# A change to a kernel

A Trainium2 kernel in raw Bass. Each change is traced through the code before it is run; then its result is given, and at the end why.

## The inputs

From the reference program:

~~~python
kernel_name = 'mk_cond_seq_d1_seqx_r4_e2ad25'
~~~

The reference program's inputs, by name, type and shape:

~~~text
x: float32 [2, 1024, 256]
itok_B_34_63: int32 [2]
fside_Bx16xSxS_0: float32 [2, 16, 1024, 1024]
mask_Bx1xSxS_bk0: bool [2, 1, 1024, 1024]
L0_cond_W_ada: float32 [256, 512]
L0_cond_b_ada: float32 [512]
L0_cond_Wq: float32 [256, 256]
L0_cond_bq: float32 [256]
L0_cond_Wk: float32 [256, 256]
L0_cond_bk: float32 [256]
L0_cond_Wv: float32 [256, 256]
L0_cond_bv: float32 [256]
L0_cond_Wo: float32 [256, 256]
L0_cond_bo: float32 [256]
L0_cond_W1: float32 [256, 1024]
L0_cond_b1: float32 [1024]
L0_cond_W2: float32 [1024, 256]
L0_cond_b2: float32 [256]
L0_cond_g2: float32 [256]
L0_cond_beta2: float32 [256]
~~~

## The kernel

This version passes the check below. Parts that the changes do not touch are left out, as marked.

~~~python
import math
from contextlib import ExitStack
import numpy as np
import concourse.bass as bass
from concourse import mybir
P = 128
B, S, D, H, F = 2, 1024, 256, 16, 1024
HD = D // H
U = B * H
T = S // P
DC = D // P
FC = F // P
GT = 4
GN = GT * P
NG = S // GN
# ... lines 16 to 19 left out
QUADS = 4
QW = S // QUADS
# ... lines 22 to 27 left out
EPS = 1e-5
MASKED = -3.0e38
NO_KEY = 1.5e38
# ... lines 31 to 37 stand in the diff
TWO_PI_3 = 2 * math.pi - TWO_PI_1 - TWO_PI_2
PI_BELOW = 3.1415925
F32 = mybir.dt.float32
# ... lines 41 to 46 left out
def layer_kernel(nc, a, out):
    q_parts = nc.dram_tensor("q_parts", (U, PARTS, HD, S), BF16, kind="Internal").ap()
    k_parts = nc.dram_tensor("k_parts", (U, PARTS, HD, S), BF16, kind="Internal").ap()
    x1_dram = nc.dram_tensor("x1_dram", (B, S, D), F32, kind="Internal").ap()
    ctx = ExitStack()
    with ctx:
        def sb(name, shape, dt=F32):
            return ctx.enter_context(nc.sbuf_tensor(name, shape, dt))
        def sem(name):
            return ctx.enter_context(nc.semaphore(name))
# ... lines 57 to 61 left out
        def as_row(name, n):
            return a[name].rearrange("(o n) -> o n", o=1).broadcast_to([P, n])
        def as_columns(name):
            return a[name].rearrange("(c p) -> p c", p=P)
# ... lines 66 to 68 left out
        def early_sb(name, shape, dt=F32):
            return early.enter_context(nc.sbuf_tensor(name, shape, dt))
        ident, ident_bf = sb("ident", [P, P]), sb("ident_bf", [P, P], BF16)
        v_all = sb("v_all", [P, U, T, HD])
        ctx_all = sb("ctx_all", [P, B, T, D])
        q_st = sb("q_st", [P, 2, S], BF16)
        k_st = sb("k_st", [P, 2, S], BF16)
        v_st = sb("v_st", [P, 2, T, VW])
        raw_ctx = sb("raw_ctx", [P, QW])
        neg_max = sb("neg_max", [P, 2, T])
        inv_sum = sb("inv_sum", [P, QW // P, QUADS])
        cols = sb("cols", [P, 2 * FC + 2 * DC])
        t_i, t_bf = sb("t_i", [P, B], I32), sb("t_bf", [P, B], BF16)
        w_o = early_sb("w_o", [P, DC, D])
        w_1 = early_sb("w_1", [P, DC, F])
        w_2 = early_sb("w_2", [P, FC, D])
# ... lines 85 to 90 stand in the diff
        taken = [0]
        def carve(*shape, dt=F32):
            n = int(np.prod(shape)) // {U8: 4, BF16: 2}.get(dt, 1)
# ... lines 94 to 103 left out
        def over(row, n):
            return row.rearrange("p (o k) -> p o k", o=1).broadcast_to([P, n, row.shape[-1]])
        x1 = ctx_all
        mask_u8 = [carve(T, S, dt=U8) for _ in range(B)]
        w_q, w_k, w_v = (carve(DC, D) for _ in range(3))
        w_ada = carve(DC, 2 * D)
        mod = carve(B, 2 * D)
# ... lines 111 to 115 left out
        b_v = carve(D)
        b_ada = carve(2 * D)
        small = carve(32)
        freqs, b_q, b_k, b_qs = small[:, 0:1], small[:, 1:3], small[:, 3:5], small[:, 5:7]
        t_f, t_q, t_hi, t_lo = small[:, 8:10], small[:, 10:12], small[:, 12:14], small[:, 14:16]
        angle, turns, silu, e_neg = small[:, 16:20], small[:, 20:24], small[:, 24:28], small[:, 28:32]
        stats = carve(B, T, 6)
        mean_var = carve(B, T, 2)
# ... lines 124 to 130 stand in the diff
        silu_ready, ada_ready = sem("silu_ready"), sem("ada_ready")
        var_ready, std_ready, x1_ready = sem("var_ready"), sem("std_ready"), sem("x1_ready")
        xT_ready, xT_saved = sem("xT_ready"), sem("xT_saved")
# ... lines 134 to 142 left out
        def load_bias(sp, u, t):
            sp.dma_start(ring[:, t, :], a["bias"][u, t * P:(t + 1) * P, :]).then_inc(bias_in[t], 16)
        def load_stacks(sp, u, parity):
            for src, dst, stack in ((q_parts, q_st, Q_STACK), (k_parts, k_st, K_STACK)):
                for slot, first, end in stack:
                    rows = slice(slot * HD, (slot + end - first) * HD)
                    sp.dma_start(dst[rows, parity, :], src[u, first:end, :, :].rearrange("a d s -> (a d) s"))\
                      .then_inc(stacks_in[parity], 16)
        def stored_parts(groups):
            return 16 * PARTS * groups
        def b_qk(n):
            return (b_qs, b_k)[n // DC][:, n % DC:n % DC + 1]
# ... lines 155 to 161 stand in the diff
        ffn_loads = [
            (w_o[:, :, :], as_chunks("Wo")), (w_1[:, :, :], as_chunks("W1")), (w_2[:, :, :], as_chunks("W2")),
            (b_1, as_columns("b1")),
            (g_2, as_columns("g2")), (beta_2, as_columns("beta2")),
        ]
        def project_v(pe, k):
            for i in range(2):
                pe.wait_ge(v_saved, 2 * k + i + 1)
                for j in range(2):
                    t = 2 * i + j
                    for kc in range(DC):
                        last = nc.tensor.matmul(banks[:, 4 + i, j * D:(j + 1) * D],
# ... lines 174 to 176 left out
        def save_v(dve, k):
            b, g = divmod(k, NG)
            for i in range(2):
                dve.wait_ge(v_ready, 2 * k + i + 1)
                kt = g * GT + 2 * i
                nc.vector.tensor_tensor(
                    v_all[:, b * H:(b + 1) * H, kt:kt + 2, :].rearrange("p h t d -> p t h d"),
                    banks[:, 4 + i, :].rearrange("p (t h d) -> p t h d", t=2, h=H),
                    over(b_v, 2).rearrange("p t (h d) -> p t h d", h=H),
                    ALU.add).then_inc(v_saved, 1)
        block = ctx.enter_context(nc.Block())
        @block.sync
        def _(sp):
            for dst, src in early_loads:
                sp.dma_start(dst, src, allow_slow_non_contiguous=True).then_inc(early_in, 16)
            sp.dma_start(w_ada, as_chunks("W_ada")).then_inc(w_ada_in, 16)
            for b in range(B):
                sp.dma_start(x1[:, b, :, :], a["x"][b, :, :].rearrange("(t p) d -> p t d", p=P))\
                  .then_inc(x_in_ready[b], 16)
                for dst, src in (const_loads if b == 0 else []):
                    sp.dma_start(dst, src, allow_slow_non_contiguous=True).then_inc(consts_in, 16)
            for b in range(B):
                sp.dma_start(mask_u8[b], a["mask"][b, :, :].rearrange("(t p) k -> p t k", p=P))\
# ... lines 200 to 208 stand in the diff
                if k + 1 < B * NG:
                    store_x1(k + 1)
                if k == NG:
                    for s in range(2):
                        for n in range(QK):
                            sp.wait_ge(parts_saved[s][n], stored_parts(NG // 2))
                    load_stacks(sp, 0, 0)
                    load_stacks(sp, 1, 1)
                for n in range(QK):
                    sp.wait_ge(part3_ready[b], QK * g + n + 1)
                    dst = (q_parts, k_parts)[n // DC]
                    first_head = b * H + (n % DC) * (H // DC)
                    for part in range(PARTS):
                        sp.dma_start(dst[first_head:first_head + H // DC, part, :, g * GN:(g + 1) * GN],
                                     qk_parts[k % 2][:, n, part, :]).then_inc(parts_saved[k % 2][n], 16)
        @block.gpsimd
        def _(pool):
# ... lines 226 to 231 left out
            pool.tensor_copy(ident_bf[:, :], ident[:, :]).then_inc(fixed_ready, 1)
            for dst, src in ffn_loads:
                pool.dma_start(dst, src, allow_slow_non_contiguous=True).then_inc(ffn_w_in, 16)
        @block.scalar
        def _(act):
# ... lines 237 to 240 left out
            def deviation(b):
                act.wait_ge(var_ready, b + 1)
                act.activation(rstd[:, b, :], mean_var[:, b, :, 1], ACT.Sqrt).then_inc(std_ready, 1)
# ... lines 244 to 247 left out
            act.activation(w_q, w_q, ACT.Copy, scale=HD ** -0.5).then_inc(w_q_scaled, 1)
            def copy_xT(k):
                act.wait_ge(xT_ready, k + 1)
                for c in range(DC):
                    act.activation(xT[k % 2][:, c, :], banks[:, c, :], ACT.Copy).then_inc(xT_saved, 1)
            def convert_mask(first, end):
                for i in range(first, min(end, T * B)):
                    if i % T == 0:
                        act.wait_ge(mask_in[i // T], 16)
                    act.activation(neg_mask[:, i // T, i % T, :], mask_u8[i // T][:, i % T, :], ACT.Copy,
                                   scale=MASKED).then_inc(mask_done, 1)
            def second_part(k, n):
                m = QK * k + n
                act.wait_ge(residue_ready, 2 + m + 1)
                act.activation(qk_parts[k % 2][:, n, 1, :], residue[m % RESIDUES], ACT.Copy)\
# ... lines 263 to 265 left out
            for k in range(B * NG):
                b, g = divmod(k, NG)
                for n in range(QK):
# ... lines 269 to 271 left out
                    act.activation(qk_parts[k % 2][:, n, 0, :], banks[:, 2 + n % 2, :], ACT.Identity,
# ... lines 273 to 285 left out
        def _(dve):
# ... lines 287 to 291 left out
            dve.sem_inc(residue_ready, 2)
            dve.sem_inc(v_saved, 2)
            dve.sem_inc(shifted, LEAD)
# ... lines 295 to 333 left out
            nc.vector.tensor_scalar(b_qs, b_q, HD ** -0.5, None, ALU.mult).then_inc(b_qs_ready, 1)
            variance(0)
            def modulate(k):
                b, g = divmod(k, NG)
                tiles = range(g * GT, (g + 1) * GT)
                if g == 0:
# ... lines 340 to 342 left out
                    step(nc.vector.tensor_tensor(mod[:, b, :], banks[:, 6 + b, :], b_ada, ALU.add))
                    step(nc.vector.tensor_scalar(mod[:, b, 0:D], mod[:, b, 0:D], 1.0, None, ALU.add))
                for t in tiles:
                    last = nc.vector.scalar_tensor_tensor(
                        x1[:, b, t, :], x1[:, b, t, :], mean_var[:, b, t, 0:1], mod[:, b, 0:D],
                        ALU.subtract, ALU.mult)
                step(last)
                for t in tiles:
                    last = nc.vector.scalar_tensor_tensor(
                        x1[:, b, t, :], x1[:, b, t, :], rstd[:, b, t:t + 1], mod[:, b, D:2 * D],
                        ALU.mult, ALU.add)
                last.then_inc(x1_ready, 1)
            def third_part(k, n):
                m = QK * k + n
                dve.wait_ge(part2_ready, m + 1)
                nc.vector.tensor_tensor(qk_parts[k % 2][:, n, 2, :], residue[m % RESIDUES],
                                        qk_parts[k % 2][:, n, 1, :], ALU.subtract).then_inc(part3_ready[0], 1)
            modulate(0)
            for k in range(B * NG):
                b, g = divmod(k, NG)
# ... lines 363 to 366 left out
                for n in range(QK):
                    m = QK * k + n
                    dve.wait_ge(part1_ready, m + 1)
                    if m >= RESIDUES:
                        b_free, n_free = divmod(m - RESIDUES, QK * NG)
                        dve.wait_ge(part3_ready[b_free], n_free + 1)
                    nc.vector.scalar_tensor_tensor(residue[m % RESIDUES], banks[:, 2 + n % 2, :], b_qk(n),
                                                   qk_parts[k % 2][:, n, 0, :], ALU.add, ALU.subtract)\
# ... lines 375 to 382 left out
        def _(pe):
            pe.sem_inc(xT_saved, DC)
            pe.wait_ge(silu_ready, 1)
            pe.wait_ge(w_ada_in, 16)
            for i in range(B):
                for c in range(DC):
                    last = nc.tensor.matmul(banks[:, 6 + i, :], silu_wide[:, c * B + i, :], w_ada[:, c, :],
# ... lines 390 to 392 left out
            def transpose_x1(k):
                b, g = divmod(k, NG)
                pe.wait_ge(x1_ready, k + 1)
                pe.wait_ge(xT_saved, DC * k + DC)
                for c in range(DC):
                    for i in range(GT):
                        last = nc.tensor.transpose(banks[:, c, i * P:(i + 1) * P],
                                                   x1[:, b, g * GT + i, c * P:(c + 1) * P], ident[:, :])
# ... lines 401 to 404 left out
            for k in range(B * NG):
                for n in range(QK):
                    w, c = (w_q, w_k)[n // DC], n % DC
                    pe.wait_ge(residue_ready, QK * k + n + 1)
                    for kc in range(DC):
                        if n == 0:
                            pe.wait_ge(xT_saved, DC + DC * k + kc + 1)
                        last = nc.tensor.matmul(banks[:, 2 + n % 2, :], w[:, kc, c * P:(c + 1) * P],
# ... lines 413 to 416 left out
                    project_v(pe, k)
        masked = sem("masked")
# ... lines 419 to 425 stand in the diff
        back_ready = sem("back_ready")
        inv_ready, ctx_stored = sem("inv_ready"), sem("ctx_stored")
# ... lines 428 to 436 stand in the diff
            act.activation(raw_ctx[:, :], banks[:, 6, 0:QW], ACT.Copy).then_inc(raw_saved, 1)
        def back(pe, u):
# ... lines 439 to 445 stand in the diff
            dve.wait_ge(back_ready, u + 2)
            nc.vector.reciprocal(inv_sum[:, :, :], out_back[:, :, :, HD]).then_inc(inv_ready, 1)
        def normalise(dve, u):
            dve.wait_ge(inv_ready, u + 1)
            dst = ctx_all[:, bass.ds(u // H, 1), :, bass.ds((u % H) * HD, HD)]\
                .rearrange("p o (j i) d -> p (o i) j d", i=QW // P)
            nc.vector.tensor_tensor(
                dst, out_back[:, :, :, 0:HD],
                inv_sum[:, :, :].rearrange("p i (j o) -> p i j o", o=1)
                .broadcast_to([P, QW // P, QUADS, HD]),
                ALU.mult).then_inc(ctx_stored, 1)
        def transpose_ctx(pe, k):
            b, g = divmod(k, NG)
            for c in range(DC):
                for i in range(GT):
                    last = nc.tensor.transpose(banks[:, DC * g + c, i * P:(i + 1) * P],
                                               ctx_all[:, b, g * GT + i, c * P:(c + 1) * P], ident[:, :])
# ... lines 463 to 469 left out
        def _(sp):
            def head(u, parity, ahead=True):
                for t in range(T):
                    sp.wait_ge(pt_ready[1], T + T * u - T + t + 1)
                    load_bias(sp, u, t)
                    if t == 5 and ahead:
                        sp.wait_ge(scores_ready, T * u)
                        load_stacks(sp, u + 1, 1 - parity)
            for s in range(2):
                for n in range(QK):
                    sp.wait_ge(parts_saved[s][n], stored_parts(NG * B // 2))
            head(1, 1)
            head_pairs(sp, 2, U - 2, head)
            head(U - 2, 0)
            head(U - 1, 1, ahead=False)
        @block.gpsimd
        def _(pool):
            def mask(u, t):
                pool.wait_ge(bias_in[t], 16 * u + 16)
                pool.tensor_tensor(
                    ring[:, t, :], ring[:, t, :],
                    neg_mask[:, bass.ds(u // H, 1), t, :].rearrange("p o k -> p (o k)"),
                    ALU.add).then_inc(masked, 1)
# ... lines 493 to 499 stand in the diff
                pool.wait_ge(part2_ready, m + 1)
                pool.tensor_tensor(qk_parts[k % 2][:, n, 2, :], residue[m % RESIDUES],
                                   qk_parts[k % 2][:, n, 1, :], ALU.subtract).then_inc(part3_ready[1], 1)
# ... lines 503 to 507 left out
            head_pairs(pool, H, U, head)
        @block.vector
        def _(dve):
            def shift(u, parity, t):
# ... lines 512 to 514 left out
                else:
                    in_ring = (masked, len(POOL_MASKED) * u + POOL_MASKED.index(t) + 1)
                wait_apart(dve, (scores_ready, T * u + t + 1), in_ring)
                nc.vector.tensor_tensor_reduce(
                    out=ring[:, t, :], in0=banks[:, s:s + 2, :].rearrange("p b n -> p (b n)"),
                    in1=ring[:, t, :], scale=-1.0, scalar=NO_KEY, op0=ALU.add, op1=ALU.min,
                    accum_out=neg_max[:, parity, t:t + 1]).then_inc(shifted, 1)
            def head(u, parity, normalises=True, ahead=True):
                for t in range(T):
                    if t == 0:
                        dve.wait_ge(pv_done, u + 1)
                    if t + LEAD < T:
# ... lines 527 to 542 stand in the diff
            head(0, 0, normalises=False)
            head(1, 1, normalises=False)
            head_pairs(dve, 2, U - 2, head)
            head(U - 2, 0)
            head(U - 1, 1, ahead=False)
            invert_sums(dve, U - 2)
            normalise(dve, U - 2)
        @block.scalar
        def _(act):
# ... lines 552 to 555 left out
            def head(u, parity, saves=True, ahead=True):
                for t in range(T):
# ... lines 558 to 561 left out
                    if t == 0:
                        act.wait_ge(pv_done, u + 1)
                        if saves:
                            save_raw(act, u - 2)
                    if t == 4:
                        act.activation(
                            v_st[:, parity, :, 0:HD],
                            v_all[:, bass.ds(u, 1), :, :].rearrange("p o t d -> p (o t) d"),
                            ACT.Copy).then_inc(v_staged, 1)
                    for half in range(2 if t in ACT_TILES else 1):
# ... lines 572 to 581 stand in the diff
            head_pairs(act, 2, U - 2, head)
            head(U - 2, 0)
            head(U - 1, 1, ahead=False)
            save_raw(act, U - 2)
        @block.tensor
        def _(pe):
            def scores(u, parity, t, b):
# ... lines 589 to 592 left out
                if t in PE_MASKED:
                    for c in range(S // 512):
                        nc.tensor.matmul(banks[:, s + c, :], ident_bf[:, :],
                                         neg_mask[:, b, t, c * 512:(c + 1) * 512], start=True, stop=False)
                for c in range(S // 512):
                    last = nc.tensor.matmul(banks[:, s + c, :], q_st[:, parity, t * P:(t + 1) * P],
# ... lines 599 to 613 stand in the diff
                                                   ring[:, t, kt * P:(kt + 1) * P], ident[:, :])
# ... lines 615 to 624 stand in the diff
                                            start=(kt == 0), stop=(kt == T - 1))
                if kt == T - 1:
                    last.then_inc(pv_done, 1)
            def head(u, parity, b, ahead=True, before=2):
                for t in range(T):
                    if t + LEAD < T:
# ... lines 631 to 638 stand in the diff
                        values(u - 1, 1 - parity, t)
            pe.sem_inc(pt_ready[1], T)
            pe.sem_inc(pv_done, 2)
            pe.sem_inc(back_ready, 1)
# ... lines 643 to 650 left out
            head(0, 0, 0, before=0)
# ... lines 652 to 654 left out
            head(1, 1, 0, before=1)
            head_pairs(pe, 2, H, lambda u, parity: head(u, parity, 0))
            pe.wait_ge(mask_done, T * B)
# ... lines 658 to 664 stand in the diff
            for k in range(NG):
                transpose_ctx(pe, k)
            for kt in range(T):
                values(U - 1, 1, kt)
        early.close()
        gated_1 = [sb(f"gated_1_{part}", [P, FC, GN], F32R) for part in ("hi", "lo")]
        gated_0_hi = sb("gated_0_hi", [P, FC, GN], F32R)
        w_o_hi, w_o_lo = sb("w_o_hi", [P, DC, D], F32R), sb("w_o_lo", [P, DC, D], F32R)
        w_1_hi, w_2_hi = sb("w_1_hi", [P, DC, F], F32R), sb("w_2_hi", [P, FC, D], F32R)
        w_1_lo, w_2_lo = sb("w_1_lo", [P, DC, F], F32R), sb("w_2_lo", [P, FC, D], F32R)
        hT_1 = [sb(f"hT_1_{part}", [P, NG * DC, GN], F32R) for part in ("hi", "lo")]
        sig = sb("sig", [P, 2, GN])
        unsplit = sb("unsplit", [P, STAGED, GN])
# ... lines 678 to 684 stand in the diff
        hT_hi, hT_lo = zip(hT_0, hT_1)
        ctxT_hi, ctxT_lo = hT_1
        x2 = v_all[:, :, :, :].rearrange("p u t d -> p (u t d)").rearrange("p (b t d) -> p b t d", b=B, t=T)
        xn = ctx_all
        rows_in = sem("rows_in")
        x1_back = [sem(f"x1_back{b}") for b in range(B)]
# ... lines 691 to 697 stand in the diff
        up_ready, sig_ready, gated_ready = sem("up_ready"), sem("sig_ready"), sem("gated_ready")
        gated_hi_ready, gated_split = sem("gated_hi_ready"), sem("gated_split")
        down_ready, x2_biased, y_ready = sem("down_ready"), sem("x2_biased"), sem("y_ready")
        stored, dve_step3, b_1s_ready = sem("stored"), sem("dve_step3"), sem("b_1s_ready")
# ... lines 702 to 707 stand in the diff
            return tensor[:, bass.ds(b, 1), first:first + n, :].rearrange("p o t d -> p (o t) d")
        @block.sync
        def _(sp):
            sp.wait_ge(x1_saved, 16 * NG * B)
            for b in range(B):
                sp.wait_ge(v_staged, H * (b + 1))
                sp.dma_start(x2[:, b, :, :], x1_dram[b, :, :].rearrange("(t p) d -> p t d", p=P))\
# ... lines 715 to 722 stand in the diff
                    sp.dma_start(out[b, g * GN:(g + 1) * GN, :].rearrange("(c p) d -> p c d", p=P),
                                 of_batch(x2, b, g * GT, GT)).then_inc(stored, 16)
# ... lines 725 to 738 stand in the diff
                        pool.wait_ge(gated_hi_ready, FC * NG * b + FC * g + f + 1)
# ... lines 740 to 760 stand in the diff
            act.wait_ge(masked, len(POOL_MASKED) * U)
            act.wait_ge(scores_ready, T * U)
            act.activation(w_o_hi[:, :, :], w_o[:, :, :], ACT.Copy).then_inc(w_hi_ready, 1)
            def copy_ctxT(k):
                act.wait_ge(ctxT_ready, k + 1)
                for c in range(DC):
                    i = DC * (k % NG) + c
                    act.activation(ctxT_hi[:, i, :], banks[:, i, :], ACT.Copy).then_inc(ctxT_hi_ready, 1)
            def deviation_x2(k):
                act.wait_ge(var3_ready, k + 1)
                act.activation(rstd3[:, GT * k:GT * (k + 1)], mean_var3[:, GT * k:GT * (k + 1), 1],
                               ACT.Sqrt).then_inc(std3_ready, 1)
            def normalise_x2(k):
                b = k // NG
                act.wait_ge(shift3_ready, k + 1)
                for t in range(GT * k, GT * (k + 1)):
                    last = act.activation(xn[:, b, t - b * T, :], x2[:, b, t - b * T, :], ACT.Identity,
                                          scale=rstd3[:, t:t + 1], bias=shift3[:, t:t + 1])
                last.then_inc(xn_ready, 1)
            def copy_hT(k):
                act.wait_ge(hT_ready, k + 1)
                for c in range(DC):
                    i = DC * (k % NG) + c
                    if k > 0:
                        act.wait_ge(hT_split, DC * (k - 1) + c + 1)
                    for dst in (unsplit[:, c, :], hT_hi[k // NG][:, i, :]):
                        last = act.activation(dst, banks[:, xn_bank(k, c), :], ACT.Identity,
                                              scale=g_2[:, c:c + 1], bias=beta_2[:, c:c + 1])
                    last.then_inc(hT_saved, 1)
            def split_weight(hi, w):
                act.activation(hi[:, :, :], w[:, :, :], ACT.Copy).then_inc(w_hi_ready, 1)
            def activate(b):
                for n in range(NG * FC + 1):
                    done = FC * NG * b + n
                    if n < NG * FC:
                        act.wait_ge(up_ready, done + 1)
                        act.wait_ge(gated_ready, UP_BANKS + done - 2 + 1)
                        act.activation(sig[:, n % 2, :], banks[:, n % UP_BANKS, :], ACT.Sigmoid, scale=1.702,
                                       bias=b_1s[:, n % FC:n % FC + 1]).then_inc(sig_ready, 1)
                    if n > 0:
                        g, f = divmod(n - 1, FC)
                        act.wait_ge(gated_ready, UP_BANKS + done)
# ... lines 803 to 819 stand in the diff
            copy_hT(1)
            act.wait_ge(b_1s_ready, 1)
            activate(0)
            deviation_x2(2)
            deviation_x2(3)
            normalise_x2(2)
            normalise_x2(3)
            act.activation(sig[:, 0, 0:1], ident[:, 0:1], ACT.Sigmoid)
            act.wait_ge(gated_split, STAGED + NG * FC)
            copy_hT(2)
            copy_hT(3)
            activate(1)
        @block.vector
        def _(dve):
# ... lines 834 to 838 left out
            def split_ctxT(k):
                for c in range(DC):
                    i = DC * (k % NG) + c
                    dve.wait_ge(ctxT_hi_ready, DC * k + c + 1)
                    nc.vector.tensor_tensor(ctxT_lo[:, i, :], banks[:, i, :], ctxT_hi[:, i, :].bitcast(F32),
# ... lines 844 to 854 stand in the diff
                    t = g * GT + 2 * i + c
                    last = nc.vector.bn_stats(stats3[:, b * T + t, :], x2[:, b, t, :])
                step(last)
            def variance_x2(k):
                for t in range(GT * k, GT * (k + 1)):
                    last = nc.vector.bn_aggr(mean_var3[:, t, :], stats3[:, t, :])
                step(last)
                variance = mean_var3[:, GT * k:GT * (k + 1), 1]
                nc.vector.tensor_scalar(variance, variance, EPS, None, ALU.add).then_inc(var3_ready, 1)
            def shift_x2(k):
                dve.wait_ge(std3_ready, k + 1)
                root = rstd3[:, GT * k:GT * (k + 1)]
                step(nc.vector.reciprocal(root, root))
                nc.vector.scalar_tensor_tensor(shift3[:, GT * k:GT * (k + 1)],
                                               mean_var3[:, GT * k:GT * (k + 1), 0], -1.0, root,
                                               ALU.mult, ALU.mult).then_inc(shift3_ready, 1)
            dve.sem_inc(gated_ready, UP_BANKS)
            dve.sem_inc(x2_ready, 4)
            dve.sem_inc(y_ready, 2)
            dve.wait_ge(w_hi_ready, 1)
            nc.vector.tensor_tensor(w_o_lo[:, :, :], w_o[:, :, :], w_o_hi[:, :, :].bitcast(F32), ALU.subtract)\
              .then_inc(w_o_split, 1)
            def split_hT(k):
                for c in range(DC):
                    i = DC * (k % NG) + c
                    dve.wait_ge(hT_saved, DC * k + c + 1)
                    nc.vector.tensor_tensor(hT_lo[k // NG][:, i, :], unsplit[:, c, :],
                                            hT_hi[k // NG][:, i, :].bitcast(F32), ALU.subtract)\
                      .then_inc(hT_split, 1)
            def gate(b, g, late_sums):
                for f in range(FC):
# ... lines 886 to 888 left out
                    nc.vector.scalar_tensor_tensor(unsplit[:, f % STAGED, :], banks[:, f % UP_BANKS, :],
                                                   b_1[:, f:f + 1], sig[:, f % 2, :],
                                                   ALU.add, ALU.mult).then_inc(gated_ready, 1)
                    if f in late_sums:
                        add_proj(NG + g, late_sums.index(f))
            def add_down(b, g):
                dve.wait_ge(x2_biased, NG * b + g + 1)
                for i in range(2):
                    dve.wait_ge(down_ready, 2 * NG * b + 2 * g + i + 1)
                    pair = x2[:, b, g * GT + 2 * i:g * GT + 2 * i + 2, :]
# ... lines 899 to 910 stand in the diff
            for i in range(2):
                add_proj(1, i)
            variance_x2(1)
            split_hT(0)
# ... lines 915 to 921 stand in the diff
            variance_x2(3)
            shift_x2(2)
# ... lines 924 to 928 left out
            dve.wait_ge(hT_split, DC * GROUPS)
# ... lines 930 to 934 left out
        def _(pe):
            def project(k, halves=range(2)):
                g = k % NG
                pe.wait_ge(ctxT_lo_ready, DC * k + DC)
                for i in halves:
                    pe.wait_ge(x2_ready, 2 * k + i + 1)
                    for j in range(2):
                        t = 2 * i + j
# ... lines 943 to 949 stand in the diff
                    last.then_inc(proj_ready, 1)
            def transpose_xn(k):
                b, g = divmod(k, NG)
                pe.wait_ge(xn_ready, k + 1)
                for c in range(DC):
                    for i in range(GT):
                        last = nc.tensor.transpose(banks[:, xn_bank(k, c), i * P:(i + 1) * P],
                                                   xn[:, b, g * GT + i, c * P:(c + 1) * P], ident[:, :])
                last.then_inc(hT_ready, 1)
            def up(b, g, blocks=range(FC)):
                pe.wait_ge(hT_split, DC * NG * b + DC * (g + 1))
                for f in blocks:
                    pe.wait_ge(gated_ready, FC * NG * b + FC * g + f + 1)
                    for n, (left, right) in enumerate(EXACT):
                        for kc in range(DC):
                            last = nc.tensor.matmul(
                                banks[:, f % UP_BANKS, :], (w_1_hi, w_1_lo)[left][:, kc, f * P:(f + 1) * P],
# ... lines 967 to 969 left out
            def down(b, g):
                pe.wait_ge(gated_split, STAGED + FC * NG * b + FC * g + FC)
                for i in range(2):
                    pe.wait_ge(y_ready, 2 * NG * b + 2 * g + i + 1)
                    for j in range(2):
                        t = 2 * i + j
                        for n, (left, right) in enumerate(EXACT):
                            for f in range(FC):
                                last = nc.tensor.matmul(
                                    banks[:, UP_BANKS + i, j * D:(j + 1) * D],
                                    (gated_hi[g], gated_lo[g])[left][:, f, t * P:(t + 1) * P],
                                    (w_2_hi, w_2_lo)[right][:, f, :],
# ... lines 982 to 999 stand in the diff
            transpose_xn(1)
            pe.wait_ge(ctxT_lo_ready, DC * GROUPS)
            up(0, 0, range(2, FC))
            pe.wait_ge(hT_saved, DC * NG)
            project(3)
            up(0, 1)
            pe.wait_ge(w_2_split, 1)
            pe.wait_ge(x2_ready, 4 + 2 * (NG + 1))
# ... lines 1008 to 1017 left out
_INS = {
    "x": "x", "itok": "itok_B_34_63", "bias": "fside_Bx16xSxS_0", "mask": "mask_Bx1xSxS_bk0",
    "W_ada": "L0_cond_W_ada", "b_ada": "L0_cond_b_ada", "Wq": "L0_cond_Wq", "bq": "L0_cond_bq",
    "Wk": "L0_cond_Wk", "bk": "L0_cond_bk", "Wv": "L0_cond_Wv", "bv": "L0_cond_bv", "Wo": "L0_cond_Wo",
    "bo": "L0_cond_bo", "W1": "L0_cond_W1", "b1": "L0_cond_b1", "W2": "L0_cond_W2", "b2": "L0_cond_b2",
    "g2": "L0_cond_g2", "beta2": "L0_cond_beta2",
}
def kernel(**inputs):
# ... lines 1026 to 1028 left out
    arrays["bias"] = arrays["bias"].reshape(U, S, S)
    arrays["mask"] = arrays["mask"].reshape(B, S, S)
    half = D // 2
    arrays["freqs"] = np.exp(np.arange(half, dtype=np.float32) * np.float32(-math.log(10000.0) / (half - 1)))
    arrays["ident"] = np.eye(P, dtype=np.float32)
# ... lines 1034 to 1036 left out
    out = nc.dram_tensor("out_x", (B, S, D), F32, kind="ExternalOutput").ap()
# ... lines 1038 to 1040 left out
~~~

## The check

Each version is built for the chip and then run in the instruction-level simulator with its race detector on. The run must end, and the outputs must be finite and agree with the reference within bounds. A version can fail by a data race, a semaphore race, a deadlock, NaN or inf, wrong values, a read of memory that it has not written, or a refusal by the build. The simulator fills memory that was never written with NaN and refuses most reads of bytes that still belong to an earlier tile.

## Change 1, to the kernel above

~~~diff
--- before.py
+++ after.py
@@ -31,7 +31,9 @@
 PE_MASKED = (6,)
 POOL_MASKED = [t for t in range(T) if t not in PE_MASKED]
 ACT_TILES = (2, 5)
-FAR_TILES = (3, 5, 7)
+PT_BANKS = (4, 5, 7)
+ACT_SAVES = [(t, half) for t in range(T) for half in range(2 if t in ACT_TILES else 1)]
+DVE_SAVES = [(t, 1) for t in range(T) if t not in ACT_TILES]
 MAGIC = 1.5 * 2.0**23
 TWO_PI_1 = 6.28125
 TWO_PI_2 = round((2 * math.pi - TWO_PI_1) * 2**20) / 2**20
@@ -85,6 +87,7 @@
         neg_mask = early_sb("neg_mask", [P, B, T, S], BF16)
         ring = early_sb("ring", [P, T, S])
         big = early_sb("big", [P, 2, T, S])
+        x1_b_o, b_o_row = early_sb("x1_b_o", [P, GT, D]), early_sb("b_o_row", [P, D])
         odd_parts = early_sb("odd_parts", [P, QK, PARTS, GN], BF16)
         banks = ctx.enter_context(nc.psum_tensor("banks", [P, 8, 512], F32))
         big_words = big[:, :, :, :].rearrange("p a t s -> p (a t s)")
@@ -124,7 +127,7 @@
         rstd = carve(B, T)
         consts_in, w_in, ffn_w_in = sem("consts_in"), sem("w_in"), sem("ffn_w_in")
         x_in_ready = [sem(f"x_in_ready{b}") for b in range(B)]
-        x1_saved = sem("x1_saved")
+        x1_b_o_ready, x1_saved = sem("x1_b_o_ready"), sem("x1_saved")
         early_in, w_ada_in = sem("early_in"), sem("w_ada_in")
         mask_in, mask_done = [sem(f"mask_in{b}") for b in range(B)], sem("mask_done")
         angle_ready, sin_ready, en_ready = sem("angle_ready"), sem("sin_ready"), sem("en_ready")
@@ -155,7 +158,7 @@
         early_loads = [(t_i[:, :], as_row("itok", B)), (freqs, a["freqs"].rearrange("(p o) -> p o", o=1))]
         const_loads = [
             (ident[:, :], a["ident"]), (b_ada, as_row("b_ada", 2 * D)), (b_q, as_columns("bq")),
-            (b_k, as_columns("bk")), (b_v, as_row("bv", D)),
+            (b_k, as_columns("bk")), (b_v, as_row("bv", D)), (b_o_row[:, :], as_row("bo", D)),
         ]
         b_1, b_1s = cols[:, 0:FC], cols[:, FC:2 * FC]
         g_2, beta_2 = cols[:, 2 * FC:2 * FC + DC], cols[:, 2 * FC + DC:]
@@ -200,9 +203,9 @@
                   .then_inc(mask_in[b], 16)
             def store_x1(k):
                 b, g = divmod(k, NG)
-                sp.wait_ge(x1_ready, k + 1)
+                sp.wait_ge(x1_b_o_ready, k + 1)
                 sp.dma_start(x1_dram[b, g * GN:(g + 1) * GN, :].rearrange("(c p) d -> p c d", p=P),
-                             x1[:, b, g * GT:(g + 1) * GT, :]).then_inc(x1_saved, 16)
+                             x1_b_o[:, :, :]).then_inc(x1_saved, 16)
             store_x1(0)
             for k in range(B * NG):
                 b, g = divmod(k, NG)
@@ -419,7 +422,7 @@
         scores_ready = sem("scores_ready")
         probs_ready = sem("probs_ready")
         pt_ready = [sem(f"pt_ready{i}") for i in range(2)]
-        pt_saved = [sem(f"pt_saved{i}") for i in range(2)]
+        act_saved, dve_saved = sem("act_saved"), sem("dve_saved")
         v_staged = sem("v_staged")
         pv_done = sem("pv_done")
         raw_saved = sem("raw_saved")
@@ -428,9 +431,18 @@
         pts = [big[:, i, :, :] for i in range(2)]
         HALF = T // 2
         ctxT_ready = sem("ctxT_ready")
-        out_back = banks[:, 7, 0:QW].rearrange("p (i j w) -> p i j w", i=QW // P, j=QUADS)
+        out_back = banks[:, 6, 0:QW].rearrange("p (i j w) -> p i j w", i=QW // P, j=QUADS)
         def pt_bank(half, t):
-            return 4 if half == 0 else 7 if t in FAR_TILES else 5
+            return PT_BANKS[(2 * t + half) % 3]
+        def wait_half_saved(pe, u, t, half):
+            saves, saved = (ACT_SAVES, act_saved) if (t, half) in ACT_SAVES else (DVE_SAVES, dve_saved)
+            pe.wait_ge(saved, len(saves) * (u + 1) + saves.index((t, half)) + 1)
+        def wait_bank_free(pe, u, t, half):
+            if 2 * t + half >= 3:
+                wait_half_saved(pe, u, *divmod(2 * t + half - 3, 2))
+            else:
+                last = max(g for g in range(2 * T) if g % 3 == 2 * t + half)
+                wait_half_saved(pe, u - 1, *divmod(last, 2))
         def save_raw(act, u):
             act.wait_ge(pv_done, u + 3)
             act.wait_ge(back_ready, u + 1)
@@ -439,7 +451,7 @@
             pe.wait_ge(raw_saved, u + 2)
             pe.wait_ge(ctx_stored, u + 1)
             for i in range(QW // P):
-                last = nc.tensor.transpose(banks[:, 7, i * P:(i + 1) * P],
+                last = nc.tensor.transpose(banks[:, 6, i * P:(i + 1) * P],
                                            raw_ctx[:, i * P:(i + 1) * P], ident[:, :])
             last.then_inc(back_ready, 1)
         def invert_sums(dve, u):
@@ -493,7 +505,13 @@
             def head(u, parity):
                 for t in POOL_MASKED:
                     mask(u, t)
-            pool.wait_ge(x1_ready, B * NG)
+            for i in range(B * NG):
+                b, g = divmod(i, NG)
+                pool.wait_ge(x1_ready, i + 1)
+                if i > 0:
+                    pool.wait_ge(x1_saved, 16 * i)
+                pool.tensor_tensor(x1_b_o[:, :, :], x1[:, b, g * GT:(g + 1) * GT, :], over(b_o_row[:, :], GT),
+                                   ALU.add).then_inc(x1_b_o_ready, 1)
             pool.wait_ge(mask_done, T)
             for m in range(QK * NG, QK * NG * B):
                 k, n = divmod(m, QK)
@@ -527,16 +545,18 @@
                         shift(u, parity, t + LEAD)
                     elif ahead:
                         shift(u + 1, 1 - parity, t + LEAD - T)
+                    if t == 0 and normalises:
+                        invert_sums(dve, u - 2)
                     if t not in ACT_TILES:
                         dve.wait_ge(pt_ready[1], T + T * u + t + 1)
                         nc.vector.tensor_copy(pts[parity][:, HALF:T, t * P:(t + 1) * P],
                                               banks[:, pt_bank(1, t), :].rearrange("p (k q) -> p k q", k=HALF))\
-                          .then_inc(pt_saved[1], 1)
-                    if t == 1 and normalises:
-                        invert_sums(dve, u - 2)
+                          .then_inc(dve_saved, 1)
+                    if t == 0 and normalises:
                         normalise(dve, u - 2)
             dve.wait_ge(x1_saved, 16 * NG * B)
             dve.sem_inc(ctx_stored, 1)
+            dve.sem_inc(dve_saved, len(DVE_SAVES))
             for t in range(LEAD):
                 shift(0, 0, t)
             save_v(dve, B * NG - 1)
@@ -572,10 +592,9 @@
                         act.wait_ge(pt_ready[half], T * half + T * u + t + 1)
                         act.activation(pts[parity][:, half * HALF:(half + 1) * HALF, t * P:(t + 1) * P],
                                        banks[:, pt_bank(half, t), :].rearrange("p (k q) -> p k q", k=HALF),
-                                       ACT.Copy).then_inc(pt_saved[half], 1)
+                                       ACT.Copy).then_inc(act_saved, 1)
             act.sem_inc(raw_saved, 1)
-            for i in range(2):
-                act.sem_inc(pt_saved[i], 1)
+            act.sem_inc(act_saved, len(ACT_SAVES))
             exponentials(0, 0, 0)
             head(0, 0, saves=False)
             head(1, 1, saves=False)
@@ -599,15 +618,10 @@
                                             k_st[:, parity, c * 512:(c + 1) * 512],
                                             start=t not in PE_MASKED, stop=True)
                 last.then_inc(scores_ready, 1)
-            def transposes(u, t, normalises):
+            def transposes(u, t):
                 pe.wait_ge(probs_ready, T * u + t + 1)
                 for half in range(2):
-                    if half == 1 and t in FAR_TILES:
-                        pe.wait_ge(pt_saved[half], T * u + t)
-                        if t == FAR_TILES[0] and normalises:
-                            pe.wait_ge(ctx_stored, u)
-                    else:
-                        pe.wait_ge(pt_saved[half], T * u + t + 1)
+                    wait_bank_free(pe, u, t, half)
                     for k in range(HALF):
                         kt = half * HALF + k
                         last = nc.tensor.transpose(banks[:, pt_bank(half, t), k * P:(k + 1) * P],
@@ -615,10 +629,11 @@
                     last.then_inc(pt_ready[half], 1)
             def values(u, parity, kt):
                 if kt == 0:
-                    for half in range(2):
-                        pe.wait_ge(pt_saved[half], T * u + T + 1)
+                    pe.wait_ge(act_saved, len(ACT_SAVES) * (u + 2))
+                    pe.wait_ge(dve_saved, len(DVE_SAVES) * (u + 2))
                     pe.wait_ge(v_staged, u + 1)
                     pe.wait_ge(raw_saved, u + 1)
+                    pe.wait_ge(ctx_stored, u + 1)
                 for j in range(QUADS):
                     last = nc.tensor.matmul(banks[VW * j:VW * (j + 1), 6, 0:QW], v_st[:, parity, kt, :],
                                             pts[parity][:, kt, j * QW:(j + 1) * QW],
@@ -631,8 +646,8 @@
                         scores(u, parity, t + LEAD, b)
                     elif ahead:
                         scores(u + 1, 1 - parity, t + LEAD - T, b)
-                    transposes(u, t, before >= 2)
-                    if t == 1 and before >= 2:
+                    transposes(u, t)
+                    if t == 0 and before >= 2:
                         back(pe, u - 2)
                     if before >= 1 and t % 2:
                         values(u - 1, 1 - parity, t - 1)
@@ -658,7 +673,6 @@
             head_pairs(pe, H, U - 2, lambda u, parity: head(u, parity, 1))
             head(U - 2, 0, 1)
             head(U - 1, 1, 1, ahead=False)
-            pe.wait_ge(pt_saved[1], T * U + 1)
             back(pe, U - 2)
             pe.wait_ge(shifted, LEAD + T * U)
             pe.wait_ge(ctx_stored, 1 + H)
@@ -678,7 +692,7 @@
         hT_0 = [sb(f"hT_0_{part}", [P, NG * DC, GN], F32R) for part in ("hi", "lo")]
         gated_0 = [gated_0_hi, sb("gated_0_lo", [P, FC, GN], F32R)]
         spare = sb("spare", [P, GN])
-        b_o, b_2 = sb("b_o", [P, D])[:, :], sb("b_2", [P, D])[:, :]
+        b_2 = sb("b_2", [P, D])[:, :]
         stats3, mean_var3 = sb("stats3", [P, B * T, 6]), sb("mean_var3", [P, B * T, 2])
         rstd3, shift3 = sb("rstd3", [P, B * T]), sb("shift3", [P, B * T])
         gated_hi, gated_lo = zip(gated_0, gated_1)
@@ -691,7 +705,7 @@
         w_hi_ready, w_o_split, w_1_split, w_2_split = (sem(n) for n in ("w_hi_ready", "w_o_split", "w_1_split",
                                                                         "w_2_split"))
         ctxT_hi_ready, ctxT_lo_ready = sem("ctxT_hi_ready"), sem("ctxT_lo_ready")
-        x1_biased, proj_ready, x2_ready = sem("x1_biased"), sem("proj_ready"), sem("x2_ready")
+        proj_ready, x2_ready = sem("proj_ready"), sem("x2_ready")
         var3_ready, std3_ready, shift3_ready = sem("var3_ready"), sem("std3_ready"), sem("shift3_ready")
         xn_ready = sem("xn_ready")
         hT_ready, hT_saved, hT_split = sem("hT_ready"), sem("hT_saved"), sem("hT_split")
@@ -702,6 +716,8 @@
         GROUPS = B * NG
         UP_BANKS = 4
         EXACT = ((0, 0), (0, 1), (1, 0))
+        def proj_bank(g, i):
+            return (4, 5, 7, 6)[2 * g + i]
         def xn_bank(k, c):
             return (0, 6, 0, 2)[k] + c
         def of_batch(tensor, b, first, n):
@@ -715,8 +731,7 @@
                   .then_inc(x1_back[b], 16)
             sp.wait_ge(scores_ready, T * U)
             sp.wait_ge(masked, len(POOL_MASKED) * U)
-            for dst, name in ((b_o, "bo"), (b_2, "b2")):
-                sp.dma_start(dst, as_row(name, D)).then_inc(rows_in, 16)
+            sp.dma_start(b_2, as_row("b2", D)).then_inc(rows_in, 16)
             with sp.Fori(0, B) as b:
                 for g in range(NG):
                     sp.wait_ge(y_ready, 2 + 2 * NG * b + 2 * g + 2)
@@ -725,14 +740,10 @@
             sp.wait_ge(stored, 16 * B * NG)
         @block.gpsimd
         def _(pool):
-            pool.wait_ge(rows_in, 2 * 16)
-            def add_rows(k, row, done):
+            def add_b_2(k):
                 x2_g = x2[:, k // NG, (k % NG) * GT:(k % NG + 1) * GT, :]
-                pool.tensor_tensor(x2_g, x2_g, over(row, GT), ALU.add).then_inc(done, 1)
-            def bias_x1(b):
-                pool.wait_ge(x1_back[b], 16)
-                for g in range(NG):
-                    add_rows(NG * b + g, b_o, x1_biased)
+                pool.wait_ge(xn_ready, k + 1)
+                pool.tensor_tensor(x2_g, x2_g, over(b_2, GT), ALU.add).then_inc(x2_biased, 1)
             def split_gated(b):
                 for g in range(NG):
                     for f in range(FC):
@@ -740,21 +751,19 @@
                         pool.tensor_tensor(gated_lo[g][:, f, :], unsplit[:, f % STAGED, :],
                                            gated_hi[g][:, f, :].bitcast(F32), ALU.subtract)\
                             .then_inc(gated_split, 1)
-            bias_x1(0)
             pool.wait_ge(pt_ready[1], T + T * U)
             pool.wait_ge(w_hi_ready, 2)
+            pool.tensor_tensor(w_2_lo[:, :, :], w_2[:, :, :], w_2_hi[:, :, :].bitcast(F32), ALU.subtract)\
+                .then_inc(w_2_split, 1)
+            pool.wait_ge(w_hi_ready, 3)
             pool.tensor_tensor(w_1_lo[:, :, :], w_1[:, :, :], w_1_hi[:, :, :].bitcast(F32), ALU.subtract)\
                 .then_inc(w_1_split, 1)
-            pool.wait_ge(w_hi_ready, 3)
-            pool.tensor_tensor(w_2_lo[:, :, :], w_2[:, :, :], w_2_hi[:, :, :].bitcast(F32), ALU.subtract)\
-                .then_inc(w_2_split, 1)
-            bias_x1(1)
+            pool.wait_ge(rows_in, 16)
             pool.sem_inc(gated_split, STAGED)
             for b in range(B):
                 split_gated(b)
                 for k in range(NG * b, NG * (b + 1)):
-                    pool.wait_ge(xn_ready, k + 1)
-                    add_rows(k, b_2, x2_biased)
+                    add_b_2(k)
         @block.scalar
         def _(act):
             act.wait_ge(ffn_w_in, 16 * len(ffn_loads))
@@ -803,17 +812,17 @@
                         act.activation(gated_hi[g][:, f, :], unsplit[:, f % STAGED, :], ACT.Copy)\
                            .then_inc(gated_hi_ready, 1)
             act.sem_inc(sig_ready, 2)
-            split_weight(w_1_hi, w_1)
-            act.activation(rstd3[:, 0:1], ident[:, 0:1], ACT.Sqrt)
+            split_weight(w_2_hi, w_2)
             copy_ctxT(0)
             copy_ctxT(1)
-            split_weight(w_2_hi, w_2)
+            split_weight(w_1_hi, w_1)
             save_raw(act, U - 1)
+            act.activation(sig[:, 1, 0:1], ident[:, 0:1], ACT.Sqrt)
+            deviation_x2(0)
             copy_ctxT(2)
-            deviation_x2(0)
             normalise_x2(0)
+            copy_hT(0)
             copy_ctxT(3)
-            copy_hT(0)
             deviation_x2(1)
             act.activation(sig[:, 0, 0:1], ident[:, 0:1], ACT.Sigmoid)
             normalise_x2(1)
@@ -844,11 +853,11 @@
                                             ALU.subtract).then_inc(ctxT_lo_ready, 1)
             def add_proj(k, i):
                 b, g = divmod(k, NG)
-                dve.wait_ge(x1_biased, k + 1)
+                dve.wait_ge(x1_back[b], 16)
                 dve.wait_ge(proj_ready, 2 * k + i + 1)
                 pair = x2[:, b, g * GT + 2 * i:g * GT + 2 * i + 2, :]
                 nc.vector.tensor_tensor(
-                    pair, banks[:, 4 + 2 * g + i, :].rearrange("p (c d) -> p c d", c=2), pair,
+                    pair, banks[:, proj_bank(g, i), :].rearrange("p (c d) -> p c d", c=2), pair,
                     ALU.add).then_inc(x2_ready, 1)
                 dve.wait_ge(x2_ready, 4 + 2 * k + i + 1)
                 for c in range(2):
@@ -899,12 +908,13 @@
                     nc.vector.tensor_tensor(
                         pair, banks[:, UP_BANKS + i, :].rearrange("p (c d) -> p c d", c=2), pair,
                         ALU.add).then_inc(y_ready, 1)
+            nc.vector.tensor_scalar(b_1s, b_1, 1.702, None, ALU.mult).then_inc(b_1s_ready, 1)
             split_ctxT(0)
             split_ctxT(1)
+            add_proj(0, 0)
             invert_sums(dve, U - 1)
             normalise(dve, U - 1)
-            for i in range(2):
-                add_proj(0, i)
+            add_proj(0, 1)
             variance_x2(0)
             shift_x2(0)
             split_ctxT(2)
@@ -915,7 +925,7 @@
             shift_x2(1)
             split_ctxT(3)
             split_hT(1)
-            nc.vector.tensor_scalar(b_1s, b_1, 1.702, None, ALU.mult).then_inc(b_1s_ready, 1)
+            dve.wait_ge(hT_split, DC * NG)
             gate(0, 0, (3, 6))
             gate(0, 1, (3, 6))
             variance_x2(2)
@@ -943,7 +953,7 @@
                         for n, (left, right) in enumerate(EXACT):
                             for kc in range(DC):
                                 last = nc.tensor.matmul(
-                                    banks[:, 4 + 2 * g + i, j * D:(j + 1) * D],
+                                    banks[:, proj_bank(g, i), j * D:(j + 1) * D],
                                     (ctxT_hi, ctxT_lo)[left][:, DC * g + kc, t * P:(t + 1) * P],
                                     (w_o_hi, w_o_lo)[right][:, kc, :],
                                     start=(n == 0 and kc == 0), stop=(n == len(EXACT) - 1 and kc == DC - 1))
@@ -982,18 +992,18 @@
                                     start=(n == 0 and f == 0),
                                     stop=(n == len(EXACT) - 1 and f == FC - 1))
                     last.then_inc(down_ready, 1)
-            back(pe, U - 1)
             pe.wait_ge(w_o_split, 1)
             project(0)
+            back(pe, U - 1)
+            project(1, (0,))
             pe.wait_ge(raw_saved, 1 + U)
             pe.wait_ge(ctx_stored, 1 + U)
-            pe.wait_ge(ctxT_lo_ready, DC * NG)
+            project(1, (1,))
             transpose_ctx(pe, 2)
-            project(1)
             transpose_ctx(pe, 3)
-            project(2, (0,))
+            pe.wait_ge(ctxT_lo_ready, DC * 3)
             transpose_xn(0)
-            project(2, (1,))
+            project(2)
             pe.wait_ge(w_1_split, 1)
             up(0, 0, range(2))
             pe.wait_ge(x2_ready, 4 + 2 * NG)
~~~

### Trace

1. Hunks in order.
- PT_BANKS, ACT_SAVES and DVE_SAVES replace FAR_TILES.
- x1_b_o [P,4,256] and b_o_row [P,256] join the early SBUF.
- Semaphore x1_b_o_ready is added, const_loads gains `bo`, and store_x1 stores x1_b_o.
- act_saved and dve_saved replace pt_saved.
- out_back and back move from bank 7 to bank 6. The probability transposes rotate over banks 4, 5, 7, and two wait helpers appear.
- Pool builds x1 + b_o per group.
- invert_sums and normalise move to t == 0. values gains a ctx_stored wait.
- Late part: b_o and x1_biased go, proj_bank gives 4, 5, 7, 6, w_2 is split before w_1, and the ACT, DVE and PE orders change.

2. Space, in bytes per partition. Early: w_o 2048, w_1 8192, w_2 8192, neg_mask 32768, ring 32768, big 65536, odd_parts 4·3·512·2 = 12288, new 4096 + 1024; sum 166912. Lasting: idents 768, v_all 16384, ctx_all 16384, q_st and k_st 8192, v_st 2048 (VW = 32), raw_ctx 1024, neg_max 64, inv_sum 32, cols 80, t_i/t_bf 12; sum 44988. Total 211900. The Trainium skill's SBUF page leaves about 208 KiB (224 − 16), about 212,800 bytes, so about 900 remain. A tensor in an omitted line could eat this; none is printed.

3. Does Pool's new x1 loop close a cycle or race? For i = 0 Pool needs x1_ready 1; SP's store_x1(0) needs x1_b_o_ready 1. For i = 3 Pool needs x1_saved 48, thus store 2, which SP issues in its k = 1 trip after only batch-0 part3 waits, and DVE serves those. store_x1(3) precedes SP's batch-1 part3 waits. The removed `x1_ready, B * NG` wait is contained in i = 3. `pool.wait_ge(x1_saved, 16 * i)` protects x1_b_o from overwrite during its DMA. DVE's `x1_saved, 16 * NG * B` still precedes any normalise into ctx_all, and covers Pool's reads.

4. Is b_o_row there before Pool reads it? Pool copies ident, loaded in the same const_loads, in its first part. The wait is in lines 226 to 231, left out. A shared count for ident must be the whole list, and the diff alters no literal in any consts_in wait. x1_ready also follows b_ada of that list.

5. Bank rotation: slot g = 2t + half. Slots 0, 1, 2 of a head wait for slots 15, 13, 14 of the previous one, that is (7,1) DVE, (6,1) DVE, (7,0) ACT. ACT_SAVES has 10 entries and DVE_SAVES 6, both in the issuing loops' order. For u = 0 the need is at most 10 or 6, met by the sem_incs. For u = 5, (2,0) is g = 4 and needs (0,1): 6·6 + 1 = 37, which is the sixth head's first DVE save after the initial 6. Each semaphore has one incrementing engine. values(u) asks 10(u+2) and 6(u+2): all of head u, plus the initial set. That closes reads of unfinished pts.

6. Bank 6 now holds values and out_back. In head(u), save_raw(u-2) reads it, back(u-2) waits raw_saved u (1 initial plus u−1 saves), DVE inverts and normalises, and ctx_stored becomes u. values(u-1, 0) waits ctx_stored (u−1)+1 = u. So ACT, PE and DVE touch the bank in turn. First trip: values(0) needs 1, from DVE's sem_inc. Head 2: values(1) needs 2, from normalise(0). Last: values(31) needs 32, from normalise(30). No accumulation group is open when back writes, since kt = 7 ended in the previous head and saved data has left.

7. Could t == 0 deadlock? DVE shifts tile LEAD, then waits for back(u-2). PE reaches back after scores(LEAD) and transposes(u,0), whose slots 0 and 1 need only saves of head u−1. ACT's save_raw(u-2) needs pv_done u+1, from values(u-2), finished in head u−1. DVE's copy of (0,1) is not needed before back. The chain runs forward.

8. The removed `pt_saved[1]` wait before the final back guarded bank 7. The final back now writes bank 6, guarded by raw_saved 32 and ctx_stored 31; bank 7 is next written by project(1,(0,)), after values(31)'s full save waits.

9. Addresses after early.close(), offsets from w_o, assuming in-order placement: ring 51200 to 83968, big from there. w_2_hi is 61440 to 69632 (ring tiles 2 to 4); w_2_lo is 77824 to 86016, entering pts[0] by 2048 bytes. Pool now writes w_2_lo earlier. Suspicion: pt_ready[1] at its end is raised before values(30, 6) and (30, 7), which read pts[0]. Pool also waits `w_hi_ready, 2`, an increment ACT issues after save_raw(U - 2), which waited pv_done 33 = 2 + 31, so values(30) is complete. Tile 7 of the ring is covered by pt_ready[1]. w_2_hi's tiles are covered by ACT's own pt_ready[0] wait for t = 7, since matmuls complete in order.

10. b_2, stats3 and neighbours lie from 149504 to about 151168, inside x1_b_o (149504 to 153600). SP and DVE both waited x1_saved 64. rstd3 follows var3_ready. The dummy Sqrt into sig sits in old pts[0], after pv_done 34.

11. Late PE. project(0) uses banks 4 and 5, x2_ready 1 and 2 (initial 4). back(31) needs raw_saved 33: ACT gives it after copy_ctxT(1) and w_1_hi, independent of this back. project(1,(0,)) takes bank 7. DVE's add_proj(0,0) needs proj_ready 1, already sent; invert_sums(31) needs back_ready 33; normalise gives ctx_stored 33. Only then project(1,(1,)) writes bank 6. That orders DVE's read before the matmul.

12. transpose_ctx(2) and (3) overwrite banks 0 to 3. The removed `ctxT_lo_ready, DC * NG` is inside project(1) (2 + 2 = 4). transpose_xn(0) reuses banks 0, 1 behind ctxT_lo_ready 6. ACT: deviation(0), copy_ctxT(2), normalise(0), copy_hT(0), copy_ctxT(3). DVE: shift(0), split(2), add_proj(1), variance(1), split_hT(0), shift(1). Each need is supplied earlier: copy_hT(0) needs transpose_xn(0), which needs split(2), which needs copy_ctxT(2).

13. transpose_xn(1) writes banks 6 and 7 after x2_ready 8, thus after both add_proj(1). project(3) writes 7, 6 after hT_saved 4. down uses 4 and 5 after x2_ready 10, so add_proj(2) has read them. ctxT slots 0, 1 are rewritten after transpose_ctx(2), behind project(0).

14. b_o is added once, through x1_dram; add_proj waits x1_back[b]. add_b_2 follows rows_in 16 and xn_ready. b_1s reads cols after w_hi_ready 1, behind ACT's ffn_w_in wait. The new DVE wait hT_split 4 is met by its own splits and guards unsplit. w_1's late split precedes up by w_1_split.

15. No printed line leaves a fault. The riskiest access is back writing bank 6, closed by `pe.wait_ge(ctx_stored, u + 1)` in values and the raw_saved wait in back. The residual risk is the margin of about 900 bytes and the omitted waits. The forecast is that the version should pass.

Verdict before the run: it passes the check (chance of passing: 84 in 100).

### Result

The version passed the check. It also gave the right result on a Trainium2 chip.

## Why change 1 passed

A near version failed with a data race:

~~~text
PsumBankConflict: PSUM bank conflict (core 0): PE WRITE(banks) and the earlier Activation READ(banks) both use PSUM bank 0, partitions 0-31, and nothing orders them: the earlier instruction is Activation instruction #724 and engine PE is only synchronized with Activation instructions through #723.
Prior Instruction I-3711 : ACT Activation wait:S[ctxT_ready]>=3 out=[dt.float32r@hT_1_hi_set:[[2048, 128], [1, 512]]] in=[dt.float32@banks_set:[[4096, 128], [1, 512]], 0, 1, 0] func=ActivationFunctionType.Copy  update:S[ctxT_hi_ready]++1
[cut]
~~~

From that version to this one:

~~~diff
--- before.py
+++ after.py
@@ -820,6 +820,6 @@
             act.activation(sig[:, 1, 0:1], ident[:, 0:1], ACT.Sqrt)
             deviation_x2(0)
+            copy_ctxT(2)
             normalise_x2(0)
-            copy_ctxT(2)
             copy_hT(0)
             copy_ctxT(3)
@@ -918,7 +918,7 @@
             variance_x2(0)
             shift_x2(0)
+            split_ctxT(2)
             for i in range(2):
                 add_proj(1, i)
-            split_ctxT(2)
             variance_x2(1)
             split_hT(0)
@@ -926,4 +926,5 @@
             split_ctxT(3)
             split_hT(1)
+            dve.wait_ge(hT_split, DC * NG)
             gate(0, 0, (3, 6))
             gate(0, 1, (3, 6))
@@ -1001,4 +1002,5 @@
             transpose_ctx(pe, 2)
             transpose_ctx(pe, 3)
+            pe.wait_ge(ctxT_lo_ready, DC * 3)
             transpose_xn(0)
             project(2)
~~~

The easiest place to break is PSUM bank 0 at the first `transpose_xn`. `xn_bank(0, c)` gives banks 0 and 1. Those banks also hold `transpose_ctx(pe, 2)`, which `copy_ctxT(2)` reads on ACT and `split_ctxT(2)` reads on DVE. `pe.wait_ge(ctxT_lo_ready, DC * 3)` is a wait for 6, met only after both splits of group 2, and each split waits for its ACT copy through `ctxT_hi_ready`. PE therefore writes after both readers.

The near version lacked that wait and ran `normalise_x2(0)` before `copy_ctxT(2)`. `transpose_xn(0)` waited only on `xn_ready`, raised by an ACT instruction ahead of the copy. The message fits: PE is synchronized through #723, and #724, the copy with `wait:S[ctxT_ready]>=3`, reads bank 0. The printed part of the message does not name the PE writer, but after the transposes that raise `ctxT_ready` to 3 the next PE write to bank 0 in program order is `transpose_xn(0)`, and a later PE write there follows waits on the results of `copy_hT(0)`, which ACT issues after this copy.

Moving the copy forward puts ACT's read before `xn_ready`. DVE's split still comes after `shift_x2(0)`, so only the `ctxT_lo_ready` wait covers it; that variant was not run. The added `dve.wait_ge(hT_split, DC * NG)` orders DVE's own accesses to `unsplit` and has no part in the bank 0 fault.

The deciding rule, from the Trainium skill's PSUM page and the message, is that two engines must be ordered by bank and quadrant.

The trace in hindsight. The forecast was right. Step 12 decided it: "transpose_xn(0) reuses banks 0, 1 behind ctxT_lo_ready 6", recounted as DC * 3 = 6, with its chain through the copy and split of group 2. Step 15 named bank 6 as riskiest; the near run broke at bank 0, which step 12 had closed.

Step 4 rested on omitted lines. Step 10's start of 149504 rests on the value of `STAGED`, which is not printed. Step 2's total assumes `VW = 32` and no further tensors in omitted lines. The result settles the doubts over space and over the omitted constant-load wait.

To carry over. When a change reorders PSUM readers or reuses their bank, list every engine that still reads the old contents, and check that the next writer's wait covers the last read of each, not merely a semaphore raised earlier on one of those queues.
